# A change to a kernel

A Trainium2 kernel in raw Bass. Each change is traced through the code before it is run; then its result is given, and at the end why.

## The inputs

The reference program's inputs, by name, type and shape:

~~~text
x: float32 [4, 256, 256]
ctx_512: float32 [4, 256, 64]
mask_SxS2_bk1: bool [256, 256]
mask_BxS2_bf0: bool [4, 256]
g_xattn: float32 [2]
g_ffn: float32 [2]
L0_xattn_Wq: float32 [64, 64]
L0_xattn_Wk: float32 [64, 64]
L0_xattn_gamma_raw: float32 []
L0_ffn_gate_up_proj: float32 [4, 256, 512]
L0_ffn_down_proj: float32 [4, 256, 256]
L1_xattn_Wq: float32 [64, 64]
L1_xattn_bq: float32 [64]
L1_xattn_Wk: float32 [64, 64]
L1_xattn_bk: float32 [64]
L1_ffn_gate_w: float32 [256, 64]
L1_ffn_w_gate: float32 [64, 256, 96]
L1_ffn_w_up: float32 [64, 256, 96]
L1_ffn_w_down: float32 [64, 96, 256]
~~~

## The kernel

This version passes the check below. Parts that the changes do not touch are left out, as marked.

~~~python
from contextlib import ExitStack
import concourse.bass as bass
from concourse import mybir
F32 = mybir.dt.float32
U8 = mybir.dt.uint8
BF16 = mybir.dt.bfloat16
F16 = mybir.dt.float16
I32 = mybir.dt.int32
U32 = mybir.dt.uint32
ALU = mybir.AluOpType
ACT = mybir.ActivationFunctionType
P = 128
# ... lines 13 to 15 left out
TOP_K_EXPERTS = 8
# ... lines 17 to 21 left out
PHASES = 2
CAP = 96
W_RING = 21
X_RING = 8
X_FIRST = 12
Y_RING = 8
# ... lines 28 to 33 stand in the diff
LAST_AT = PAIRS_FROM + 3
SUM_FROM = 74
PAIR_FACTOR = 683
PAIR_SHIFT = 11
def gated_layers_kernel(nc, x, ctx_in, mask_ss, mask_bs, g_xattn, g_ffn, wq0, wk0, gamma_raw, gate_up, down,
                        wq1, bq1, wk1, bk1, router_w, w_gate_up, w_down, out):
    B, S, D = x.shape
    C = ctx_in.shape[2]
    NT = B * S // P
    HB = S // P
    NE0, _, GU = gate_up.shape
# ... lines 45 to 47 left out
    T = B * S
# ... lines 49 to 58 left out
    NR = PHASES * NE
    REGION = -(-(T // PHASES) // CAP) * CAP
    NP = NE // 2
    PAIRS = PHASES * NP
    UNITS = 2 * PAIRS
    HT = NT // PHASES
    MAX_OVER = T * TOP_K_EXPERTS // CAP + 1
    def pair_of_experts(p):
        return NP - 1 - p if p < NP else p - NP
    PAIR_ROWS, OVER_ROWS = 2 * CAP, 2 * (REGION - CAP)
    Y_OVER = (-(-(T * TOP_K_EXPERTS) // CAP // 2) * 2 + 2) * CAP
    SPARE = Y_OVER
    X_B = SPARE + PAIR_ROWS
    Y_A = X_B + NP * PAIR_ROWS
    X_OVER = Y_A + NP * PAIR_ROWS
    ROWS = X_OVER + PAIRS * OVER_ROWS
    OVER_KEYS = PAIRS * OVER_ROWS
    def pair_row(p):
        return pair_of_experts(p) * PAIR_ROWS + (0 if p < NP else X_B)
    def y_row(p):
        return pair_of_experts(p) * PAIR_ROWS + (Y_A if p < NP else X_B)
    def w_slot(p):
        return (p if p < NP else NP - 1 - pair_of_experts(p)) % W_RING
    def w_round(p):
        return p // W_RING + 1 if p < NP else len(range(w_slot(p), NP, W_RING)) + (p - NP) // W_RING
    rows_dram = nc.dram_tensor("expert_rows", [ROWS + PAIR_ROWS, D], F32, kind="Internal").ap()
    with ExitStack() as stack:
        def sb(name, shape, dt=F32):
            return stack.enter_context(nc.sbuf_tensor(name, shape, dt))
        def sem(name):
            return stack.enter_context(nc.semaphore(name))
        ident = sb("ident", [P, P])
# ... lines 91 to 104 left out
        mask_s8 = sb("mask_s8", [P, HB, S], U8)
        mask_b8 = sb("mask_b8", [P, B, S], U8)
        pen_s = sb("pen_s", [P, HB, S])
        pen_b = sb("pen_b", [P, B, S])
# ... lines 109 to 122 left out
        base = sb("base", [P, NT, D])
# ... lines 124 to 140 left out
        l_top = sb("l_top", [P, NT, TOP_K_EXPERTS])
# ... lines 142 to 148 left out
        before = sb("before", [P, P], BF16)
# ... lines 150 to 155 left out
        place8 = sb("place8", [P, NT, TOP_K_EXPERTS])
        place_at = sb("place_at", [P, NT, TOP_K_EXPERTS], U32)
        x_rows = sb("x_rows", [P, NT, D])
        empty_rows = sb("empty_rows", [P, 2 * D])
        pick_w = sb("pick_w", [P, NT, TOP_K_EXPERTS])
        n_over = sb("n_over", [P, NR])
        n_over_i = sb("n_over_i", [P, 2, NR], I32)
        over_end = sb("over_end", [P, NR])
        list_scratch = sb("list_scratch", [P, 3, NR])
        row_id = sb("row_id", [P, 1])
        over_base = sb("over_base", [P, NR])
        over_y_row = sb("over_y_row", [P, NR])
        pick_over = sb("pick_over", [P, NT, TOP_K_EXPERTS])
        pick_pair = sb("pick_pair", [P, NT, TOP_K_EXPERTS])
        pick_int = sb("pick_int", [P, NT, TOP_K_EXPERTS], I32)
# ... lines 171 to 176 stand in the diff
        over_list = sb("over_list", [1, 3, P], I32)
        over_total = sb("over_total", [1, 4], I32)
        def flat(home):
            return home[:].rearrange("p t s -> p (t s)")
        WG, WD = 2 * KC * 2 * I1, 2 * D
        wgu_own = sb("wgu", [P, 1, 7 * WG])
        wd_own = sb("wd", [P, 1, 3 * WD])
        homes = [flat(t) for t in (base, adj, sim, xn, pen, y0_t, xs)]
# ... lines 185 to 203 left out
        picked = h0_t[:].rearrange("p n i t -> p (n i t)").rearrange("p (k n) -> p k n", k=TOP_K_EXPERTS)
# ... lines 205 to 217 left out
        picked_part = over_buffer(TOP_K_EXPERTS * NE).rearrange("p (k n) -> p k n", k=TOP_K_EXPERTS)
        psum = stack.enter_context(nc.psum_tensor("psum", [P, N_BANKS, BANK], F32))
        ld = {n: sem("ld_" + n) for n in ("x", "ctx", "w", "bias", "gates", "ms", "mb", "gu", "down", "router")}
        ident_zero, ident_ready = sem("ident_zero"), sem("ident_ready")
        bank_filled = sem("bank_filled")
        evac = {who: sem(who + "_evac") for who in ("act", "dve")}
        tanh_ready = sem("tanh_ready")
        coef_ready = sem("coef_ready")
        dve_step = sem("dve_step")
        pen_step, pen_ready = sem("pen_step"), sem("pen_ready")
        sig_ready, adj_ready = sem("sig_ready"), sem("adj_ready")
        base_ready = sem("base_ready")
        var_ready, rstd_ready, shift_ready = sem("var_ready"), sem("rstd_ready"), sem("shift_ready")
        top8_ready, rest_ready = sem("top8_ready"), sem("rest_ready")
        ab_ready = sem("ab_ready")
        xn_ready = sem("xn_ready")
        h0_ready = sem("h0_ready")
        ebias_ready, exp_ready, dead_ready = sem("ebias_ready"), sem("exp_ready"), sem("dead_ready")
        l_neg_ready, e_ready, rw_ready = sem("l_neg_ready"), sem("e_ready"), sem("rw_ready")
# ... lines 237 to 243 stand in the diff
        y_landed = [sem(f"y_landed{n}") for n in range(Y_RING)]
        xt_filled, xt_copied, gu_filled = sem("xt_filled"), sem("xt_copied"), sem("gu_filled")
        silu1_ready, h_ready, y_filled, y_ready = sem("silu1_ready"), sem("h_ready"), sem("y_filled"), sem("y_ready")
        over_diag_ready, over_list_filled, over_ready = sem("over_diag_ready"), sem("over_list_filled"), sem("over_ready")
        over_x, over_w, over_landed = sem("over_x"), sem("over_w"), sem("over_landed")
        over_xt_filled, over_xt_copied, over_gu_filled = sem("over_xt_filled"), sem("over_xt_copied"), sem("over_gu_filled")
        over_silu_ready, over_h_ready = sem("over_silu_ready"), sem("over_h_ready")
        over_y_filled, over_y_ready, over_begun = sem("over_y_filled"), sem("over_y_ready"), sem("over_begun")
        gather_at_ready, summed = sem("gather_at_ready"), sem("summed")
        gather_landed = [sem(f"gather_landed{n}") for n in range(G_RING)]
        late_landed = [sem(f"late_landed{n}") for n in range(TOP_K_EXPERTS - 1 + HT)]
        pick_pairs_ready, last_turned, last_found, last_row = sem("pick_pairs_ready"), sem("last_turned"), sem("last_found"), sem("last_row")
        late_diag_ready, late_summed = sem("late_diag_ready"), sem("late_summed")
        pairs_ready, y_done = sem("pairs_ready"), sem("y_done")
        stored = sem("stored")
        fills = []
        def add_fill(name, engine):
            fills.append((name, engine))
            return len(fills) - 1
        F_CTX, F_PROJ, F_SIM, F_SCORE = {}, {}, {}, {}
        F_CTX[0] = add_fill("ctx", "act")
        F_W = add_fill("w", "dve")
        F_PROJ[0, 0], F_PROJ[1, 0] = add_fill("q0", "act"), add_fill("k0", "dve")
        F_SIM[0], F_SIM[1] = add_fill("sim", "dve"), add_fill("sim", "act")
        F_CTX[1] = add_fill("ctx", "act")
        F_PROJ[0, 1], F_PROJ[1, 1] = add_fill("q0", "act"), add_fill("k0", "act")
        F_SIM[2], F_SIM[3] = add_fill("sim", "act"), add_fill("sim", "act")
        for w in (2, 3):
            for half in range(2):
                F_PROJ[w, half] = add_fill("proj", "act")
        for b in range(B):
            F_SCORE[b] = add_fill("score", "act")
        F_ADJT, F_XNT, F_YT, F_XNT2, F_LOGIT = {}, {}, {}, {}, {}
        F_GATE, F_UP, F_DOWN = {}, {}, {}
        def add_gate_up_fills(q):
            F_GATE[q], F_UP[q] = add_fill("gate", "act"), add_fill("up", "act")
        def add_down_fill(q):
            F_DOWN[q] = add_fill("down", "act")
        for fill, name, who in ((F_ADJT, "adjt", "dve"), (F_XNT, "xnt", "act")):
            for b in (0, 1):
                fill[b] = add_fill(name, who)
        for q in range(NE0):
            if q == NE0 - 1:
                F_ADJT[2] = add_fill("adjt", "dve")
# ... lines 288 to 291 left out
        F_XNT[2] = add_fill("xnt", "act")
        F_ADJT[3] = add_fill("adjt", "dve")
        F_YT[0], F_YT[1] = add_fill("yt", "dve"), add_fill("yt", "dve")
        F_XNT[3] = add_fill("xnt", "act")
# ... lines 296 to 299 left out
        F_XNT2[0], F_XNT2[1] = add_fill("xnt2", "act"), add_fill("xnt2", "act")
        add_gate_up_fills(2 * NE0 - 1)
        F_LOGIT[0], F_LOGIT[1] = add_fill("logit", "act"), add_fill("logit", "act")
        add_down_fill(2 * NE0 - 2)
        add_down_fill(2 * NE0 - 1)
# ... lines 305 to 310 stand in the diff
        F_LOGIT[3] = add_fill("logit", "act")
        F_RANK[3] = add_fill("rank", "dve")
        F_COUNT = add_fill("count", "dve")
        def emptied(eng, i):
            who = fills[i][1]
            n = sum(1 for f in fills[:i + 1] if f[1] == who)
            eng.wait_ge(evac[who], n)
        def bank(i):
            return psum[:, i % N_BANKS, :]
# ... lines 320 to 322 left out
        def tiles_of(b):
            return range(0, NT) if b is None else range(b * HB, (b + 1) * HB)
        def span(b):
            return slice(tiles_of(b).start, tiles_of(b).stop)
        def xn_t_view(k, b, permuted):
            if permuted:
                return xn_t[:, k].rearrange("p (f e b g) -> p f e b g", f=2, e=NE0, b=B // 2)[:, b // 2, :, b % 2, :]
            return xn_t[:, k, b * S:(b + 1) * S]
        def xn_bank_view(i, k, permuted):
            src = bank(i)[:, k * S:(k + 1) * S]
# ... lines 333 to 336 left out
        def load_over(eng):
            eng.wait_ge(over_ready, 1)
            return eng.value_load(over_total[0:1, 0:1], min_val=1, max_val=MAX_OVER)
        def load_over_entry(eng, n, j, most):
            return eng.value_load(over_list[0:1, n, bass.ds(j, 1)], min_val=0, max_val=most)
        OVER_XT, OVER_Y, OVER_GU = 6, 6, 7
        LATE_BANKS = (0, 1, 6, 7)
        def pick_of(n):
            phase, m = n // (HT * TOP_K_EXPERTS), n % (HT * TOP_K_EXPERTS)
            return phase * HT + m % HT, (TOP_K_EXPERTS - 1 - m // HT)
        PICKS = NT * TOP_K_EXPERTS
        def late_sem(k, t):
            return late_landed[TOP_K_EXPERTS - 1 - k + (t - HT if k == 0 else 0)]
        block = stack.enter_context(nc.Block())
        @block.sync
        def _(sp):
# ... lines 353 to 358 left out
            sp.dma_start(gates[:, 0:2], g_xattn.rearrange("(a n) -> a n", a=1).to_broadcast([P, 2])).then_inc(ld["gates"], 16)
            sp.dma_start(gates[:, 2:4], g_ffn.rearrange("(a n) -> a n", a=1).to_broadcast([P, 2])).then_inc(ld["gates"], 16)
            sp.dma_start(gates[:, 4:5], gamma_raw.to_broadcast([P, 1])).then_inc(ld["gates"], 16)
            sp.dma_start(mask_s8[:], mask_ss.rearrange("(h p) m -> p h m", p=P)).then_inc(ld["ms"], 16)
            sp.dma_start(mask_b8[:].rearrange("p b s -> p (b s)"), mask_bs.rearrange("(a b) s -> a (b s)", a=1).to_broadcast([P, B * S])).then_inc(ld["mb"], 16)
# ... lines 364 to 368 left out
            def load_weights(p):
                if NP <= p < NP + W_RING:
                    return
                n, e = w_slot(p), pair_of_experts(p)
                if p >= NP:
                    sp.wait_ge(y_filled, 2 * (p - W_RING) + 2)
                sp.dma_start(wgu[n].rearrange("p h k n -> p (h k n)"), w_gate_up[e].rearrange("p h n -> p (h n)")).then_inc(w_landed[n], 16)
# ... lines 376 to 383 stand in the diff
                             rows_dram[pair_row(p):pair_row(p) + PAIR_ROWS].rearrange("(p h) d -> p (h d)", h=2)).then_inc(x_landed[n], 16)
            def load_over_weights(pair, half):
                sp.dma_start(over_wgu.rearrange("p k n -> p (k n)"),
                             w_gate_up[bass.ds(pair, 1), :, bass.ds(half, 1)].rearrange("a p h n -> p (a h n)")).then_inc(over_w, 16)
                sp.dma_start(over_wd, w_down[bass.ds(pair, 1), :, bass.ds(half, 1)].rearrange("a p h d -> p (a h d)")).then_inc(over_w, 16)
            def load_over_rows(first):
                sp.dma_start(over_x_row, rows_dram[bass.ds(first, 2 * CAP)].rearrange("(p h) d -> p h d", h=2)[:, 0]).then_inc(over_x, 16)
            def run_over():
                total_over = load_over(sp)
                with sp.Fori(0, total_over) as j:
                    first_next = load_over_entry(sp, 0, j + 1, ROWS - PAIR_ROWS + 1)
                    pair_next = load_over_entry(sp, 1, j + 1, NP - 1)
# ... lines 396 to 405 left out
            emptied(sp, F_SCORE[B - 1])
            for p in range(3, 7):
                load_weights(p)
            sp.wait_ge(var_ready, layernorm_count(1, B - 1))
            for p in range(7, 13):
                load_weights(p)
            sp.wait_ge(bank_filled, F_XNT[B - 1] + 1)
# ... lines 413 to 428 stand in the diff
            for placed in placed_b:
                sp.wait_ge(placed, 16 * HB * TOP_K_EXPERTS)
            load_over_rows(SPARE)
            load_over_weights(0, 0)
            sp.sem_inc(over_landed, 1)
            for p in range(NP - X_RING, NP):
                sp.wait_ge(x_landed[p % X_RING], 16 * (p // X_RING + 1))
            total_over = run_over()
            for q in range(NP, PAIRS):
                p = NP + W_RING + (q - NP) // 2
                if (q - NP) % 2 == 0 and p < PAIRS:
                    load_weights(p)
                sp.wait_ge(y_landed[q % Y_RING], 16 * (q // Y_RING + 1))
                sp.sem_inc(y_done, 1)
            for t in range(NT):
                sp.wait_ge(summed, HT * (TOP_K_EXPERTS - 1) + t + 1)
# ... lines 445 to 448 left out
            sp.sem_inc(over_begun, 1)
        @block.gpsimd
        def _(pool):
            pool.memset(ident[:], 0.0).then_inc(ident_zero, 1)
            pool.wait_ge(ident_zero, 1)
            pool.affine_select(out=ident[:], in_=ident[:], compare_op=ALU.not_equal, fill=1.0, base=0,
                               pattern=[[-1, P]], channel_multiplier=1).then_inc(ident_ready, 1)
            pool.memset(empty_rows[:], 0.0).then_inc(rows_ready, 1)
            pool.memset(minus_half[:], -0.5).then_inc(pen_step, 1)
            pool.memset(zeros[:], 0.0).then_inc(consts_ready, 1)
            pool.memset(ones_b[:], 1.0).then_inc(consts_ready, 1)
            pool.memset(ones_f[:], 1.0).then_inc(consts_ready, 1)
            pool.iota(row_id[:], [[0, 1]], base=0, channel_multiplier=1, allow_small_or_imprecise_dtypes=True).then_inc(consts_ready, 1)
            pool.memset(twos_b[:], 2.0).then_inc(consts_ready, 1)
            pool.iota(over_base[:].rearrange("p (q h) -> p q h", h=2), [[OVER_ROWS // 2, PAIRS], [0, 2]], base=0, channel_multiplier=0, allow_small_or_imprecise_dtypes=True).then_inc(consts_ready, 1)
            for n in range(PHASES):
                for h in range(2):
                    pool.iota(first_row[:, n].rearrange("p (q h) -> p q h", h=2)[:, :, h], [[PAIR_ROWS, NP]], base=OVER_KEYS + 1 + h + (1 - n) * X_B,
                              channel_multiplier=0, allow_small_or_imprecise_dtypes=True).then_inc(consts_ready, 1)
# ... lines 468 to 474 stand in the diff
            pool.tensor_scalar(pen_s[:], mask_s8[:], MASKED, None, ALU.mult).then_inc(pen_step, 1)
            pool.wait_ge(ld["mb"], 16)
            pool.tensor_scalar(pen_b[:], mask_b8[:], MASKED, None, ALU.mult).then_inc(pen_step, 1)
            pool.wait_ge(pen_step, 3)
            for b in range(B):
                for h in range(HB):
                    pool.tensor_tensor(pen[:, b * HB + h], pen_s[:, h], pen_b[:, b], ALU.add).then_inc(pen_ready, 1)
# ... lines 482 to 487 left out
            def up_times_silu(half, experts):
                for e in experts:
                    q = half * NE0 + e
                    emptied(pool, F_UP[q])
                    if q >= 2:
                        pool.wait_ge(bank_filled, F_DOWN[q - 2] + 1)
# ... lines 494 to 498 left out
            pool.tensor_scalar(a_scale[:], rstd[:, 0], coef[:, 2:3], 1.0, ALU.mult, ALU.add).then_inc(ab_ready, 1)
# ... lines 500 to 505 left out
            up_times_silu(1, (0,))
            inverse_deviation(3, 0)
            up_times_silu(1, (1,))
            inverse_deviation(3, 1)
            up_times_silu(1, (2, 3))
# ... lines 511 to 524 stand in the diff
            inverse_deviation(2, 3)
            place_first_half(4, 10)
            inverse_deviation(3, 2)
# ... lines 528 to 539 stand in the diff
                    pool.wait_ge(summed, n - G_RING + 1)
                pool.indirect_dma_start(gathered[:, n % G_RING], None, rows_dram[0:X_OVER],
                                        bass.IndirectOffsetOnAxis(ap=gather_at[:, t, k:k + 1], axis=0)).then_inc(gather_landed[n % G_RING], 16)
            def y_stored(last):
                for p in range(last - Y_RING + 1, last + 1):
                    pool.wait_ge(y_landed[p % Y_RING], 16 * (p // Y_RING + 1))
            total_over = load_over(pool)
            pool.wait_ge(pairs_ready, 1)
            pairs = [pool.value_load(pairs_needed[0:1, n:n + 1], min_val=1, max_val=NP) for n in range(HT * TOP_K_EXPERTS)]
            y_stored(NP - 1)
            pool.wait_ge(over_landed, total_over * 16 + 1)
            pool.sem_inc(over_begun, 1)
            pool.wait_ge(dead_ready, B)
# ... lines 553 to 555 left out
            def gather_late(k):
                for t in range(HT, NT):
                    n = HT * (TOP_K_EXPERTS - 1 - k) + t - HT
                    if n == G_RING:
                        pool.wait_ge(y_filled, 2 * (NP + W_RING))
                    pool.wait_ge(y_done, pairs[(t - HT) * TOP_K_EXPERTS + k])
                    pool.sem_inc(over_begun, 1)
# ... lines 563 to 565 left out
            for k in reversed(range(TOP_K_EXPERTS)):
                gather_late(k)
        @block.tensor
        def _(pe):
            def begin(i):
                if i >= N_BANKS:
                    emptied(pe, i - N_BANKS)
            pe.wait_ge(ident_ready, 1)
            def transpose_ctx(half):
                begin(F_CTX[half])
                for t in range(NT // 2):
                    last = pe.transpose(bank(F_CTX[half])[0:C, t * P:(t + 1) * P], ctx_rows[:, half * (NT // 2) + t, :], ident[:])
                last.then_inc(bank_filled, 1)
            def project(w, half):
                i = F_PROJ[w, half]
                begin(i)
                pe.matmul(bank(i)[0:C, :], w_t[:, w, :], ctx_t[:, half * HALF:(half + 1) * HALF], start=True, stop=True).then_inc(bank_filled, 1)
            def query_times_key(layer, fill, b):
                begin(fill[b])
                for h in range(HB):
                    t = b * HB + h
                    last = pe.matmul(bank(fill[b])[:, h * S:(h + 1) * S], proj_t[:, 2 * layer, t * P:(t + 1) * P],
                                     proj_t[:, 2 * layer + 1, b * S:(b + 1) * S], start=True, stop=True)
                last.then_inc(bank_filled, 1)
# ... lines 590 to 592 left out
            begin(F_W)
            for i in range(4):
                last = pe.transpose(bank(F_W)[0:C, i * C:(i + 1) * C], w_rows[:, i, :], ident[0:C, 0:C])
            last.then_inc(bank_filled, 1)
            emptied(pe, F_W)
            for half in range(2):
                if half:
                    transpose_ctx(half)
                emptied(pe, F_CTX[half])
                for w in (0, 1):
                    project(w, half)
                for w in (0, 1):
                    emptied(pe, F_PROJ[w, half])
# ... lines 606 to 615 left out
            def transpose_adj(b):
                i = F_ADJT[b]
                begin(i)
                pe.wait_ge(adj_ready, HB * (b + 1))
# ... lines 620 to 623 left out
                last.then_inc(bank_filled, 1)
            def transpose_normed(fill, rows, ready, b):
                i = fill[b]
                begin(i)
                pe.wait_ge(ready, HB * (b + 1))
# ... lines 629 to 632 left out
                last.then_inc(bank_filled, 1)
            def expert_down0(q):
# ... lines 635 to 641 left out
                last.then_inc(bank_filled, 1)
            def expert_gate_up0(q):
                half, e = q // NE0, q % NE0
                for part, fill in enumerate((F_GATE[q], F_UP[q])):
                    begin(fill)
                    for ic in range(IC):
                        for k in range(KC):
                            c = part * I0 + ic * P
                            last = pe.matmul(bank(fill)[:, ic * TE:(ic + 1) * TE], gu_w[:, e, k, c:c + P],
                                             xn_t[:, k, half * HALF + e * TE:half * HALF + (e + 1) * TE], start=k == 0, stop=k == KC - 1)
                    last.then_inc(bank_filled, 1)
            def transpose_y0(b):
                emptied(pe, F_DOWN[b // 2 * NE0 + NE0 - 1])
                i = F_YT[b]
                begin(i)
                for h in range(HB):
                    for k in range(KC):
                        t = b * HB + h
                        last = pe.transpose(bank(i)[:, h * D + k * P:h * D + (k + 1) * P],
                                            y0_t[:, k, t * P:(t + 1) * P], ident[:])
                last.then_inc(bank_filled, 1)
            def router_logits(b):
                i = F_LOGIT[b]
                emptied(pe, F_XNT2[b])
                begin(i)
                for h in range(HB):
                    t = b * HB + h
                    for k in range(KC):
                        last = pe.matmul(bank(i)[:, h * NE:(h + 1) * NE], xn_t[:, k, t * P:(t + 1) * P], router[:, k, :],
                                         start=k == 0, stop=k == KC - 1)
                last.then_inc(bank_filled, 1)
# ... lines 673 to 678 left out
            emptied(pe, F_XNT[1])
# ... lines 680 to 691 left out
            emptied(pe, F_XNT[3])
# ... lines 693 to 696 left out
            transpose_normed(F_XNT2, x_rows, x_rows_ready, 0)
            transpose_normed(F_XNT2, x_rows, x_rows_ready, 1)
# ... lines 699 to 704 left out
            def rank_rows(b):
                i = F_RANK[b]
                begin(i)
                pe.wait_ge(chosen_ready, b + 1)
                for h in range(HB):
                    t = b * HB + h
                    at = bank(i)[:, h * NE:(h + 1) * NE]
                    first = t // (NT // PHASES) * (NT // PHASES)
                    for n in range(first, t):
# ... lines 714 to 724 stand in the diff
            rank_rows(2)
            router_logits(3)
            rank_rows(3)
            begin(F_COUNT)
            for t in range(NT):
                phase, n = t // (NT // PHASES), t % (NT // PHASES)
                last = pe.matmul(bank(F_COUNT)[:, (1 - phase) * NE:(2 - phase) * NE], ones_b[:], chosen[:, t, :],
                                 start=n == 0, stop=n == NT // PHASES - 1)
            last.then_inc(bank_filled, 1)
            emptied(pe, F_COUNT)
            emptied(pe, F_LOGIT[B - 1])
            def transpose_slots(u):
# ... lines 737 to 740 left out
                for k in range(KC):
                    last = pe.transpose(psum[:, h, k * CAP:(k + 1) * CAP], x_slots[p % X_RING][:, h, k * P:(k + 1) * P],
                                        ident[0:CAP, 0:CAP])
# ... lines 744 to 764 left out
            def turn_last_pairs():
                pe.wait_ge(pick_pairs_ready, 1)
                pe.transpose(psum[0:HT * TOP_K_EXPERTS, OVER_GU, 0:P], pick_pair[:, HT:NT].rearrange("p t k -> p (t k)"), ident[:]).then_inc(last_turned, 1)
            def last_pairs_row():
                pe.wait_ge(last_found, 1)
                n = HT * TOP_K_EXPERTS
                pe.matmul(psum[0:1, OVER_GU, 0:n], last_pair_of[:], ident[0:n, 0:n], start=True, stop=True).then_inc(last_row, 1)
            def run_over(total_over):
                with pe.Fori(0, total_over) as j:
                    pe.wait_ge(over_x, j * 16 + 16)
                    pe.wait_ge(over_y_ready, j + 1)
                    pe.sem_inc(over_begun, 1)
                    for k in range(KC):
                        last = pe.transpose(psum[:, OVER_XT, k * CAP:(k + 1) * CAP], over_x_row[:, k * P:(k + 1) * P], ident[0:CAP, 0:CAP])
# ... lines 779 to 781 left out
                    pe.sem_inc(over_begun, 1)
# ... lines 783 to 788 left out
                    pe.sem_inc(over_begun, 1)
# ... lines 790 to 809 left out
            for n in range(PICKS // 2):
                t, k = pick_of(PICKS // 2 + n)
                pe.wait_ge(late_diag_ready, n + 1)
                pe.wait_ge(late_sem(k, t), 16 if k == 0 else 16 * HT)
# ... lines 814 to 818 left out
        def _(act):
            def filled(i):
                act.wait_ge(bank_filled, i + 1)
            def copy_ctx(half):
                filled(F_CTX[half])
                act.copy(ctx_t[:, half * HALF:(half + 1) * HALF], bank(F_CTX[half])[0:C, :]).then_inc(evac["act"], 1)
            def copy_projection(w, half):
# ... lines 826 to 828 left out
                if w < 2:
                    act.copy(dst, bank(i)[0:C, :]).then_inc(evac["act"], 1)
                else:
                    act.activation(dst, bank(i)[0:C, :], ACT.Identity, bias=bias1[:, w - 2:w - 1]).then_inc(evac["act"], 1)
            def copy_scaled(dst, fill, b, scale):
                filled(fill[b])
                act.mul(dst[:, span(b)].rearrange("p h s -> p (h s)"), bank(fill[b]), scale).then_inc(evac["act"], 1)
            def clear_rows():
                act.wait_ge(rows_ready, 1)
                regions = rows_dram[0:Y_A].rearrange("(e p h) d -> p e (h d)", p=CAP, h=2)
                act.dma_start(regions, empty_rows[0:CAP].rearrange("p (a n) -> p a n", a=1).to_broadcast(list(regions.shape))).then_inc(rows_cleared, 16)
# ... lines 840 to 862 left out
            for t in range(NT):
                act.activation(base[:, t], xs[:, t], ACT.Identity, bias=a_shift[:, t:t + 1], scale=a_scale[:, t:t + 1]).then_inc(base_ready, 1)
# ... lines 865 to 869 left out
            def evacuate_xnt(fill, permuted, b):
# ... lines 871 to 873 left out
                last.then_inc(evac["act"], 1)
            def evacuate_down(q):
# ... lines 876 to 880 left out
                last.then_inc(evac["act"], 1)
            def silu_and_up0(q):
# ... lines 883 to 885 left out
                act.activation(silu0[:, q % 2], bank(F_GATE[q])[:, 0:IC * TE], ACT.Silu).then_inc(evac["act"], 1)
                filled(F_UP[q])
                act.copy(up0[:, q % 2], bank(F_UP[q])[:, 0:IC * TE]).then_inc(evac["act"], 1)
# ... lines 889 to 893 left out
            def copy_logits(b):
                filled(F_LOGIT[b])
                act.copy(logits[:, span(b)].rearrange("p h n -> p (h n)"), bank(F_LOGIT[b])[:, 0:HB * NE]).then_inc(evac["act"], 1)
# ... lines 897 to 953 left out
            act.wait_ge(chosen_ready, B)
# ... lines 955 to 966 left out
            def run_over(total_over):
                act.sem_inc(over_y_ready, 1)
# ... lines 969 to 974 left out
            def store_y(p):
                n = p % Y_RING
                act.wait_ge(y_ready, 2 * p + 2)
                act.dma_start(rows_dram[y_row(p):y_row(p) + PAIR_ROWS].rearrange("(p h) d -> p (h d)", h=2),
                              y_slots[n].rearrange("p h d -> p (h d)")).then_inc(y_landed[n], 16)
            def load_rows(p):
# ... lines 981 to 987 stand in the diff
                act.wait_ge(xt_filled, 2 * (p - X_RING) + 2)
                act.dma_start(x_slots[n].rearrange("p h d -> p (h d)"),
                              rows_dram[pair_row(p):pair_row(p) + PAIR_ROWS].rearrange("(p h) d -> p (h d)", h=2)).then_inc(x_landed[n], 16)
            for u in range(UNITS):
                if u == TOTAL_AT:
# ... lines 993 to 998 left out
                if u % 2:
                    if X_FIRST <= u // 2 + X_RING < PAIRS:
# ... lines 1001 to 1007 left out
            for n in range(PICKS // 2):
                t, k = pick_of(PICKS // 2 + n)
                act.activation(late_diag[:, n], ident[:], ACT.Copy, scale=pick_w[:, t, k:k + 1]).then_inc(late_diag_ready, 1)
        @block.vector
        def _(dve):
            steps = [0]
            def link(ins):
                steps[0] += 1
                ins.then_inc(dve_step, 1)
                dve.wait_ge(dve_step, steps[0])
            def filled(i):
                dve.wait_ge(bank_filled, i + 1)
            def statistics(n, b):
# ... lines 1021 to 1028 left out
                dve.tensor_scalar(var_eps[:, n, both], mv[:, n, both, 1], EPS, None, ALU.add).then_inc(var_ready, 1)
            filled(F_W)
            dve.tensor_copy(w_t[:].rearrange("p w c -> p (w c)"), bank(F_W)[0:C, 0:4 * C]).then_inc(evac["dve"], 1)
            filled(F_PROJ[1, 0])
            dve.tensor_copy(proj_t[:, 1, 0:HALF], bank(F_PROJ[1, 0])[0:C, :]).then_inc(evac["dve"], 1)
            filled(F_SIM[0])
            dve.tensor_scalar(sim[:, 0:HB, :].rearrange("p h s -> p (h s)"), bank(F_SIM[0]), SIM_SCALE, None,
                              ALU.mult).then_inc(evac["dve"], 1)
            def keep_top(b):
                emptied(dve, F_SIM[b])
                tiles = range(b * HB, (b + 1) * HB)
                for r in range(ROUNDS):
                    for t in tiles:
                        if r:
                            dve.wait_ge(rest_ready, t % HB + 1 + HB * ((ROUNDS - 1) * b + r - 1))
                        dve.max(top8[:, t, r], (work if r else sim)[:, t]).then_inc(top8_ready, 1)
                    if r < ROUNDS - 1:
                        for t in tiles:
                            dve.wait_ge(top8_ready, t % HB + 1 + HB * (ROUNDS * b + r))
                            dve.match_replace(work[:, t], top8[:, t, r], (work if r else sim)[:, t], REMOVED).then_inc(rest_ready, 1)
                dve.wait_ge(top8_ready, HB * ROUNDS * (b + 1))
                dve.wait_ge(sig_ready, b + 1)
                for t in tiles:
                    kth = top8[:, t, (TOPK - 1) // 8, (TOPK - 1) % 8:(TOPK - 1) % 8 + 1]
                    dve.scalar_tensor_tensor(out=adj[:, t], in0=sim[:, t], scalar=kth, in1=adj[:, t], op0=ALU.is_ge,
# ... lines 1054 to 1061 left out
            def mix_adjacencies(b):
                two = span(b)
                filled(F_ADJT[b])
                dve.tensor_tensor(adj[:, two].rearrange("p h s -> p (h s)"), adj[:, two].rearrange("p h s -> p (h s)"),
                                  bank(F_ADJT[b]), ALU.add).then_inc(evac["dve"], 1)
                emptied(dve, F_ADJT[b])
                dve.wait_ge(base_ready, HB * (b + 1))
                link(dve.scalar_tensor_tensor(out=xs[:, two], in0=adj[:, two], scalar=coef[:, 1:2], in1=base[:, two],
                                              op0=ALU.mult, op1=ALU.add))
            def add_layer0(b):
                filled(F_YT[b])
                dve.scalar_tensor_tensor(out=xs[:, span(b)].rearrange("p h s -> p (h s)"), in0=bank(F_YT[b]),
                                         scalar=tg[:, 2:3], in1=xs[:, span(b)].rearrange("p h s -> p (h s)"),
                                         op0=ALU.mult, op1=ALU.add).then_inc(evac["dve"], 1)
                emptied(dve, F_YT[b])
            def masked_scores(b):
# ... lines 1078 to 1083 left out
                for t in tiles:
                    last = dve.tensor_tensor_reduce(out=work[:, t], in0=work[:, t], in1=pen[:, t], scale=1.0, scalar=FLOOR,
                                                    op0=ALU.add, op1=ALU.max, accum_out=row_max[:, t:t + 1])
# ... lines 1087 to 1090 left out
            def add_softmax(b):
# ... lines 1092 to 1099 left out
                for t in tiles:
                    last = dve.scalar_tensor_tensor(out=xs[:, t], in0=work[:, t], scalar=inv_sum[:, t:t + 1], in1=xs[:, t],
                                                    op0=ALU.mult, op1=ALU.add)
                link(last)
                dve.sem_inc(dead_ready, 1)
            def choose_experts(b):
                tiles, both = tiles_of(b), span(b)
                emptied(dve, F_LOGIT[b])
# ... lines 1108 to 1110 left out
                dve.tensor_scalar(l_neg[:, both], l_top[:, both, 0], -1.0, None, ALU.mult).then_inc(l_neg_ready, 1)
                for t in tiles:
                    last = dve.match_replace(logits_left[:, t], l_top[:, t], logits[:, t], REMOVED)
                link(last)
                dve.tensor_scalar(chosen[:, both], logits_left[:, both], REMOVED / 2, None, ALU.is_lt).then_inc(chosen_ready, 1)
# ... lines 1116 to 1122 stand in the diff
                                         in1=over_step[:, 1 - b // 2].rearrange("p (a e) -> p a e", a=1).to_broadcast([P, HB, NE]),
                                         op0=ALU.is_ge, op1=ALU.mult)
                dve.tensor_tensor(place[:, both], ranks,
                                  first_row[:, 1 - b // 2].rearrange("p (a e) -> p a e", a=1).to_broadcast([P, HB, NE]), ALU.add).then_inc(evac["dve"], 1)
                emptied(dve, F_RANK[b])
                link(dve.tensor_tensor(place[:, both], place[:, both], rw[:, both], ALU.add))
                link(dve.tensor_tensor(place[:, both], place[:, both], chosen[:, both], ALU.mult))
                for t in tiles:
                    last = dve.max(place8[:, t], place[:, t])
                link(last)
# ... lines 1133 to 1138 stand in the diff
                statistics(1, b)
            keep_top(2)
            mix_adjacencies(2)
            statistics(1, 2)
            keep_top(3)
# ... lines 1144 to 1149 left out
            emptied(dve, F_SCORE[B - 1])
# ... lines 1151 to 1154 left out
                statistics(3, b)
            choose_experts(0)
            choose_experts(1)
            place_rows(0)
            place_rows(1)
# ... lines 1160 to 1170 stand in the diff
            place_rows(3)
            filled(F_COUNT)
            dve.tensor_scalar(n_over[:], bank(F_COUNT)[:, 0:NR], 1.0, -1.0, ALU.max, ALU.add).then_inc(evac["dve"], 1)
            emptied(dve, F_COUNT)
            def list_over(step):
                region, chunk, later, second, pair, first = (over_of[:, n:n + 1] for n in range(6))
# ... lines 1177 to 1179 left out
                elif step == 1:
                    link(dve.tensor_copy(n_over[:], n_over_i[:, 1]))
                    link(dve.tensor_scalar(n_over[:, 0:1], n_over[:, 0:1], 1.0, None, ALU.add))
                elif step == 2:
                    link(dve.tensor_tensor_scan(over_end[:], n_over[:], zeros[:], 0.0, ALU.add, ALU.add))
                elif step == 3:
                    dve.tensor_copy(over_total[0:1, 0:1], over_end[0:1, NR - 1:NR])
                    link(dve.tensor_scalar(list_scratch[:, 0], over_end[:], row_id[:], 0.0, ALU.is_le, ALU.add, accum_out=region))
                elif step == 4:
                    link(dve.scalar_tensor_tensor(out=list_scratch[:, 1], in0=over_end[:], scalar=row_id[:], in1=n_over[:],
                                                  op0=ALU.is_le, op1=ALU.mult, accum_out=chunk))
                    link(dve.tensor_scalar(region, region, float(NR - 1), None, ALU.min))
                elif step == 5:
                    link(dve.tensor_tensor(chunk, row_id[:], chunk, ALU.subtract))
                    link(dve.tensor_scalar(later, region, 0.0, None, ALU.is_gt))
                    link(dve.tensor_tensor(chunk, chunk, later, ALU.add))
                elif step == 6:
                    link(dve.tensor_tensor(later, over_end[:, NR - 1:NR], row_id[:], ALU.is_gt))
                    link(dve.tensor_tensor(chunk, chunk, later, ALU.mult))
                    link(dve.tensor_copy(over_of_i[:, 0:1], region))
                    link(dve.tensor_scalar(over_of_i[:, 1:2], over_of_i[:, 0:1], 1, None, ALU.arith_shift_right))
                elif step == 7:
                    link(dve.tensor_copy(pair, over_of_i[:, 1:2]))
                    link(dve.scalar_tensor_tensor(out=second, in0=pair, scalar=-2.0, in1=region, op0=ALU.mult, op1=ALU.add))
                    link(dve.tensor_scalar(first, pair, float(OVER_ROWS), float(X_OVER - PAIR_ROWS - SPARE), ALU.mult, ALU.add))
                    link(dve.scalar_tensor_tensor(out=first, in0=chunk, scalar=float(PAIR_ROWS), in1=first, op0=ALU.mult, op1=ALU.add))
                elif step == 8:
                    link(dve.scalar_tensor_tensor(out=first, in0=chunk, scalar=0.0, in1=first, op0=ALU.is_gt, op1=ALU.mult))
                    link(dve.scalar_tensor_tensor(out=first, in0=first, scalar=float(SPARE), in1=second, op0=ALU.add, op1=ALU.add))
                    link(dve.tensor_scalar(later, pair, float(NP), -float(NP), ALU.is_ge, ALU.mult))
                    link(dve.tensor_tensor(pair, pair, later, ALU.add))
                elif step == 9:
                    dve.tensor_scalar(over_diag[:, 0], ident[:], first, None, ALU.mult)
                    dve.tensor_scalar(over_diag[:, 1], ident[:], pair, None, ALU.mult)
                    dve.tensor_scalar(over_diag[:, 2], ident[:], second, None, ALU.mult).then_inc(over_diag_ready, 1)
                elif step == 12:
                    dve.wait_ge(over_list_filled, 1)
                    link(dve.tensor_copy(over_list[:].rearrange("p n j -> p (n j)"), psum[0:1, OVER_GU, 0:3 * P]))
                    dve.sem_inc(over_ready, 1)
# ... lines 1219 to 1221 left out
                elif step == 11:
                    link(dve.tensor_scalar(over_y_row[:, 0:1], over_y_row[:, 0:1], float(CAP), None, ALU.add))
            def router_weights(b, step):
# ... lines 1225 to 1235 left out
                else:
                    dve.tensor_tensor(rw[:, both], e_val[:, both], e_scale[:, both].rearrange("p (t a) -> p t a", a=1).to_broadcast([P, HB, NE]),
# ... lines 1238 to 1252 left out
            def find_pairs(step):
# ... lines 1254 to 1261 left out
                elif step == 5:
                    dve.wait_ge(last_turned, 1)
                    dve.tensor_reduce(last_pair_of[:], psum[0:HT * TOP_K_EXPERTS, OVER_GU, 0:P], mybir.AxisListType.X, ALU.max).then_inc(last_found, 1)
                elif step == 9:
                    dve.wait_ge(last_row, 1)
                    dve.tensor_scalar(pairs_needed[:], psum[0:1, OVER_GU, 0:HT * TOP_K_EXPERTS], 1.0 - X_B // PAIR_ROWS, 1.0, ALU.add, ALU.max).then_inc(pairs_ready, 1)
            def find_y_rows(phase, step):
# ... lines 1269 to 1280 left out
                else:
                    dve.tensor_tensor(gather_at[:, tiles], main, over, ALU.add).then_inc(gather_at_ready, 1)
            def add_pick(n):
# ... lines 1284 to 1286 left out
                dve.scalar_tensor_tensor(out=x3[:, t], in0=gathered[:, n % G_RING], scalar=pick_w[:, t, k:k + 1], in1=x3[:, t],
                                         op0=ALU.mult, op1=ALU.add).then_inc(summed, 1)
# ... lines 1289 to 1332 left out
            for t in range(HT, NT):
                dve.wait_ge(late_summed, t - HT + 1)
                dve.tensor_tensor(x3[:, t], psum[:, LATE_BANKS[t - HT], 0:D], x3[:, t], ALU.add).then_inc(summed, 1)
# ... lines 1336 to 1366 left out
~~~

## The check

Each version is built for the chip and then run in the instruction-level simulator with its race detector on. The run must end, and the outputs must be finite and agree with the reference within bounds. A version can fail by a data race, a semaphore race, a deadlock, NaN or inf, wrong values, a read of memory that it has not written, or a refusal by the build. The simulator fills memory that was never written with NaN and refuses most reads of bytes that still belong to an earlier tile. The race detector takes semaphore waits and drains, with what follows from them, as order. Queue order serves between TensorE's matmuls and transposes, except in the row-tile case below; on another engine it does not order a compute instruction's write after an earlier compute instruction's read, whatever the distance. It also counts as data races, when nothing orders them, two engines on one PSUM bank and 32-partition quadrant, reads included; two matmuls from different row tiles of one tiling mode into one bank and quadrant; and two Pool instructions in which different Q7 cores both read or both write the same 16 partitions, the cores being counted from each operand's start partition. A wait on an engine's compute instruction covers its earlier compute instructions. Most reads of SBUF or PSUM bytes last written under another tensor's name are refused, padding included.

## Change 1, to the kernel above

~~~diff
--- before.py
+++ after.py
@@ -28,6 +28,7 @@
 G_RING = 8
 OVER_AFTER = 30
 TOTAL_AT = 20
+SCATTERS_BACK = 3
 LIST_FROM = 1
 LIST_AT = 8
 PAIRS_FROM = 11
@@ -171,6 +172,9 @@
         gather_at = sb("gather_at", [P, NT, TOP_K_EXPERTS], U32)
         last_pair_of = sb("last_pair_of", [HT * TOP_K_EXPERTS, 1])
         pairs_needed = sb("pairs_needed", [1, HT * TOP_K_EXPERTS], I32)
+        last_key = sb("last_key", [HT * TOP_K_EXPERTS, 1])
+        pair_keys = sb("pair_keys", [1, X_FIRST, TOP_K_EXPERTS - 1])
+        picks_needed = sb("picks_needed", [1, X_FIRST], I32)
         over_of = sb("over_of", [P, 8])
         over_of_i = sb("over_of_i", [P, 2], I32)
         over_diag = sb("over_diag", [P, 3, P])
@@ -237,7 +241,9 @@
         consts_ready, rows_ready, rows_cleared = sem("consts_ready"), sem("rows_ready"), sem("rows_cleared")
         x3_ready, x_rows_ready = sem("x3_ready"), sem("x_rows_ready")
         chosen_ready, place_ready = sem("chosen_ready"), sem("place_ready")
-        placed_a = [sem(f"placed_a{g}") for g in range(TOP_K_EXPERTS // 2)]
+        placed_a = [sem(f"placed_a{k}") for k in range(TOP_K_EXPERTS)]
+        picks_done = sem("picks_done")
+        order_found, order_row, picks_known = sem("order_found"), sem("order_row"), sem("picks_known")
         placed_b = [sem(f"placed_b{b}") for b in range(B // 2)]
         x_landed = [sem(f"x_landed{n}") for n in range(X_RING)]
         w_landed = [sem(f"w_landed{n}") for n in range(W_RING)]
@@ -305,6 +311,7 @@
         F_RANK = {}
         F_RANK[0], F_RANK[1] = add_fill("rank", "dve"), add_fill("rank", "dve")
         F_YT[2], F_YT[3] = add_fill("yt", "dve"), add_fill("yt", "dve")
+        F_ORDER = [add_fill("order", "dve") for _ in range(2)]
         F_XNT2[2], F_LOGIT[2] = add_fill("xnt2", "act"), add_fill("logit", "act")
         F_XNT2[3] = add_fill("xnt2", "act")
         F_RANK[2] = add_fill("rank", "dve")
@@ -376,8 +383,13 @@
                 sp.dma_start(wd[n].rearrange("p h d -> p (h d)"), w_down[e].rearrange("p h d -> p (h d)")).then_inc(w_landed[n], 16)
             def load_first_rows(p):
                 n = p % X_RING
-                if p < TOP_K_EXPERTS // 2:
-                    sp.wait_ge(placed_a[p], 16 * 2 * HT)
+                if p == 0:
+                    sp.wait_ge(picks_done, 2)
+                else:
+                    if p == 1:
+                        sp.wait_ge(picks_known, 1)
+                    sp.wait_ge(picks_done, sp.value_load(picks_needed[0:1, p:p + 1], min_val=1, max_val=TOP_K_EXPERTS))
+                    sp.sem_inc(over_begun, 1)
                 if p >= X_RING:
                     sp.wait_ge(xt_filled, 2 * (p - X_RING) + 2)
                 sp.dma_start(x_slots[n].rearrange("p h d -> p (h d)"),
@@ -413,16 +425,18 @@
             for p in range(13, 15):
                 load_weights(p)
             sp.wait_ge(bank_filled, F_UP[2 * NE0 - 1] + 1)
-            for p in range(X_FIRST):
-                load_first_rows(p)
             sp.wait_ge(bank_filled, F_YT[B - 1] + 1)
             sp.wait_ge(ebias_ready, NT)
             for p in range(15, 19):
                 load_weights(p)
+            for p in range(4):
+                load_first_rows(p)
             sp.wait_ge(x3_ready, NT)
             sp.wait_ge(x_rows_ready, NT)
             for p in range(19, W_RING):
                 load_weights(p)
+            for p in range(4, X_FIRST):
+                load_first_rows(p)
             for p in range(W_RING, NP):
                 sp.wait_ge(y_filled, 2 * (2 * (p - W_RING) + 1))
                 load_weights(p)
@@ -468,7 +482,9 @@
                 pool.iota(over_step[:, n].rearrange("p (q h) -> p q h", h=2), [[OVER_ROWS - PAIR_ROWS, NP], [0, 2]],
                           base=n * NP * OVER_ROWS - PAIR_ROWS - OVER_KEYS - (1 - n) * X_B,
                           channel_multiplier=0, allow_small_or_imprecise_dtypes=True).then_inc(consts_ready, 1)
-            pool.wait_ge(consts_ready, 12)
+            pool.iota(pair_keys[:], [[-PAIR_ROWS, X_FIRST], [0, TOP_K_EXPERTS - 1]], base=OVER_KEYS + 1 + (NP - 1) * PAIR_ROWS,
+                      channel_multiplier=0, allow_small_or_imprecise_dtypes=True).then_inc(consts_ready, 1)
+            pool.wait_ge(consts_ready, 13)
             pool.affine_select(out=before[:], in_=twos_b[:], compare_op=ALU.is_gt, fill=0.0, base=0,
                                pattern=[[1, P]], channel_multiplier=-1).then_inc(consts_ready, 1)
             pool.wait_ge(ld["ms"], 16)
@@ -511,14 +527,20 @@
             def scatter(t, k, placed):
                 pool.indirect_dma_start(rows_dram, bass.IndirectOffsetOnAxis(ap=place_at[:, t, k:k + 1], axis=0),
                                         x_rows[:, t, :], None).then_inc(placed, 16)
+            def picks_landed(n):
+                k = (n - SCATTERS_BACK) // HT
+                if n >= SCATTERS_BACK and (n - SCATTERS_BACK) % HT == HT - 1 and k < TOP_K_EXPERTS:
+                    pool.wait_ge(placed_a[k], 16 * HT)
+                    pool.sem_inc(picks_done, 1)
             def place_first_half(placed_from, placed_to):
                 for n in range(placed_from, placed_to):
-                    g, t, k = n // (2 * HT), n // 2 % HT, 2 * (n // (2 * HT)) + n % 2
-                    if n < 2 * HT and n % (2 * HB) == 0:
+                    t, k = n % HT, n // HT
+                    if n < HT and n % HB == 0:
                         pool.wait_ge(rows_cleared, 16)
-                        pool.wait_ge(place_ready, n // (2 * HB) + 1)
-                        pool.wait_ge(x_rows_ready, HB * (n // (2 * HB) + 1))
-                    scatter(t, k, placed_a[g])
+                        pool.wait_ge(place_ready, n // HB + 1)
+                        pool.wait_ge(x_rows_ready, HB * (n // HB + 1))
+                    scatter(t, k, placed_a[k])
+                    picks_landed(n)
             place_first_half(0, 2)
             inverse_deviation(2, 2)
             place_first_half(2, 4)
@@ -528,12 +550,15 @@
             place_first_half(10, 13)
             inverse_deviation(3, 3)
             place_first_half(13, HT * TOP_K_EXPERTS)
+            scattered = HT * TOP_K_EXPERTS
             for b in (2, 3):
                 pool.wait_ge(place_ready, b + 1)
                 pool.wait_ge(x_rows_ready, HB * (b + 1))
                 for t in tiles_of(b):
                     for k in range(TOP_K_EXPERTS):
                         scatter(t, k, placed_b[b - B // 2])
+                        picks_landed(scattered)
+                        scattered += 1
             def gather(n):
                 t, k = pick_of(n)
                 if n >= G_RING:
@@ -714,11 +739,18 @@
                         pe.matmul(at, twos_b[:], chosen[:, n, :], start=n == first, stop=False)
                     last = pe.matmul(at, before[:], chosen[:, t, :], start=t == first, stop=True)
                 last.then_inc(bank_filled, 1)
-            pe.wait_ge(consts_ready, 13)
+            pe.wait_ge(consts_ready, 14)
             rank_rows(0)
             rank_rows(1)
             transpose_y0(2)
             transpose_y0(3)
+            begin(F_ORDER[0])
+            pe.wait_ge(place_ready, B // 2)
+            pe.transpose(bank(F_ORDER[0])[0:HT * TOP_K_EXPERTS, 0:P], place8[:, 0:HT].rearrange("p t k -> p (t k)"), ident[:]).then_inc(bank_filled, 1)
+            begin(F_ORDER[1])
+            pe.wait_ge(order_found, 1)
+            pe.matmul(bank(F_ORDER[1])[0:1, 0:HT * TOP_K_EXPERTS], last_key[:], ident[0:HT * TOP_K_EXPERTS, 0:HT * TOP_K_EXPERTS],
+                      start=True, stop=True).then_inc(bank_filled, 1)
             transpose_normed(F_XNT2, x_rows, x_rows_ready, 2)
             router_logits(2)
             transpose_normed(F_XNT2, x_rows, x_rows_ready, 3)
@@ -981,7 +1013,7 @@
                 n = p % X_RING
                 if p == X_FIRST:
                     for placed in placed_a:
-                        act.wait_ge(placed, 16 * 2 * HT)
+                        act.wait_ge(placed, 16 * HT)
                 if p == NP:
                     for placed in placed_b:
                         act.wait_ge(placed, 16 * HB * TOP_K_EXPERTS)
@@ -1116,7 +1148,7 @@
             def place_rows(b):
                 tiles, both = tiles_of(b), span(b)
                 dve.wait_ge(chosen_ready, b + 1)
-                dve.wait_ge(consts_ready, 13)
+                dve.wait_ge(consts_ready, 14)
                 filled(F_RANK[b])
                 ranks = bank(F_RANK[b])[:, 0:HB * NE].rearrange("p (h e) -> p h e", h=HB)
                 dve.scalar_tensor_tensor(out=rw[:, both], in0=ranks, scalar=float(PAIR_ROWS),
@@ -1133,6 +1165,16 @@
                 link(dve.tensor_scalar(pick_over[:, both], place8[:, both], float(OVER_KEYS), float(ROWS), ALU.is_le, ALU.mult))
                 dve.scalar_tensor_tensor(out=place_at[:, both], in0=place8[:, both], scalar=-1.0 - OVER_KEYS, in1=pick_over[:, both],
                                          op0=ALU.add, op1=ALU.add).then_inc(place_ready, 1)
+            def count_picks():
+                farthest, later = over_of[0:1, 0:TOP_K_EXPERTS], list_scratch[0:1, 0, 0:X_FIRST * (TOP_K_EXPERTS - 1)].rearrange("p (n k) -> p n k", n=X_FIRST)
+                filled(F_ORDER[1])
+                dve.tensor_reduce(farthest, bank(F_ORDER[1])[0:1, 0:HT * TOP_K_EXPERTS].rearrange("p (t k) -> p k t", t=HT),
+                                  mybir.AxisListType.X, ALU.max).then_inc(evac["dve"], 1)
+                emptied(dve, F_ORDER[1])
+                link(dve.tensor_tensor(later, farthest[:, 1:].rearrange("p (a k) -> p a k", a=1).to_broadcast([1, X_FIRST, TOP_K_EXPERTS - 1]),
+                                       pair_keys[:], ALU.is_ge))
+                link(dve.tensor_reduce(list_scratch[0:1, 1, 0:X_FIRST], later, mybir.AxisListType.X, ALU.add))
+                dve.tensor_scalar(picks_needed[:], list_scratch[0:1, 1, 0:X_FIRST], 1.0, None, ALU.add).then_inc(picks_known, 1)
             keep_top(1)
             for b in (0, 1):
                 mix_adjacencies(b)
@@ -1160,11 +1202,15 @@
             for b in (2, 3):
                 add_layer0(b)
                 statistics(2, b)
+            filled(F_ORDER[0])
+            dve.tensor_reduce(last_key[:], bank(F_ORDER[0])[0:HT * TOP_K_EXPERTS, 0:P], mybir.AxisListType.X, ALU.max).then_inc(evac["dve"], 1)
+            dve.sem_inc(order_found, 1)
             masked_scores(2)
             masked_scores(3)
             for b in (2, 3):
                 add_softmax(b)
                 statistics(3, b)
+            count_picks()
             choose_experts(2)
             place_rows(2)
             choose_experts(3)
~~~

### Trace

1. Hunks, in order.
 - `SCATTERS_BACK = 3`; new SBUF `last_key` [32,1], `pair_keys` [1,12,7], `picks_needed` [1,12] I32.
 - Semaphores: `placed_a` becomes eight, one per pick; `picks_done`, `order_found`, `order_row`, `picks_known` are new.
 - Two fills `F_ORDER`, evacuated by dve, stand after `F_YT[3]`, so later banks move by two.
 - SP: `load_first_rows` waits on `picks_done`; its calls move into 0..3 and 4..11.
 - Pool: one more iota; `consts_ready` threshold 12→13 (13→14 on PE and DVE); the first half's scatter order is pick-major; `picks_landed`.
 - PE: a transpose of `place8` and a matmul on `last_key`.
 - ACT: `placed_a` threshold 16*HT.
 - DVE: a reduce into `last_key`, `sem_inc(order_found)`, `count_picks`.

2. Sizes. B=4 follows from the loops over b, and HB=2, HT=4, NT=8 fit the code's indexing (`(2, 3)`, `late_landed`). Growth in SBUF is about 4+336+48 bytes per partition; the total cannot be formed. Semaphores grow by eight; the printed names come to roughly 150.

3. Do the fill counts still match? With a = `F_XNT2[0]`: GATE7 a+2, UP7 a+3, LOGIT0 a+4, LOGIT1 a+5, DOWN6 a+6, DOWN7 a+7, RANK0 a+8, RANK1 a+9, YT2 a+10, YT3 a+11, ORDER0 a+12, ORDER1 a+13, XNT2[2] a+14, LOGIT2 a+15, XNT2[3] a+16, RANK2 a+17, LOGIT3 a+18, RANK3 a+19, COUNT a+20. PE issues in that order: YT3, ORDER0, ORDER1, XNT2[2]. DVE evacuates YT2, YT3, ORDER0, then ORDER1 in `count_picks()`, then RANK2. Both orders agree with the list, so `filled` and `emptied` count right.

4. Can `begin` close a cycle? ORDER0 needs LOGIT0 emptied, ORDER1 LOGIT1, XNT2[2] DOWN6, XNT2[3] RANK0, RANK2 RANK1, COUNT ORDER0. All of these are evacuated earlier. The fixed banks used later come after `emptied(pe, F_COUNT)` and `emptied(pe, F_LOGIT[B - 1])`, the last fill of each evacuator. No PSUM conflict arises from the shift.

5. Does PE's stop on `order_found` block DVE? DVE passes `add_layer0(2)` and `add_layer0(3)`, whose YT fills PE issued earlier, then `filled(F_ORDER[0])`. PE needs `place_ready` 2, given by `place_rows(0)` and `place_rows(1)` before that. The increment follows, PE goes on, and `count_picks` finds ORDER1 filled. There is no cycle.

6. Constants. The pool's old wait of 12 covered twelve increments; the iota on `pair_keys` makes 13 and the `affine_select` 14. PE and DVE wait 14, and `place_rows(0)` has taken that wait before `count_picks` reads `pair_keys`. That access closes.

7. Scatter order. n=0: t=0, k=0; n=3: t=3, k=0; n=4: t=0, k=1; n=31: t=3, k=7. The gate at n=0 asks `place_ready` 1 and `x_rows_ready` 2; at n=2 it asks 2 and 4. Tiles 2 and 3 are first used at n=2, so the gate suits.
 `picks_landed`: n=6 gives k=0, and scatters 0..3 have been issued; n=30 gives k=6; n=34 gives k=7, reached in the second half where `scattered` runs from 32. Each `placed_a[k]` receives 4 increments of 16, and `pool.wait_ge(placed_a[k], 16 * HT)` asks for all 64. No partial count is used. ACT's new threshold is the same 64.

8. SP waits. p=0 waits `picks_done` 2: pair 0 is pair NP-1 with the highest rows, a token has at most two picks there, and `dve.max` sorts keys descending, so they are picks 0 and 1. For p≥1 the count is 1 plus the picks k≥1 whose largest key reaches `OVER_KEYS + 1 + (NP - 1 - p) * PAIR_ROWS`. First-half rows take `first_row[:, 1]`, whose base has no X_B, so the limits agree. The values fit 1..8.
 Could SP hang at p=1..3 for a count of 8? That needs n=34, so `place_rows(2)`, which depends on XNT2[2] and the router. The weight loads 19 and 20 behind it are for expert pairs, needed only later. It ends.

9. `count_picks` operands. The `farthest` reduce reads PSUM on one partition and is followed by `emptied(dve, F_ORDER[1])`. The comparison and the sum are linked, and `picks_known` hangs on the write of `picks_needed` itself. `list_scratch` and `over_of` are rewritten later in `list_over` behind many links, and a wait on a later DVE instruction covers those reads. 84 columns need NR≥84; NP exceeds W_RING=21, though NE's line is left out. The operands look legal.

10. `last_key`. Who orders its write before PE's read? DVE: `dve.tensor_reduce(last_key[:], ...).then_inc(evac["dve"], 1)`, then at once `dve.sem_inc(order_found, 1)`. PE: `begin(F_ORDER[1])`, `pe.wait_ge(order_found, 1)`, `pe.matmul(..., last_key[:], ...)`.
 The increment is a separate instruction. The Trainium skill, under PSUM, says semaphore operations run on the sequencer, which waits only for earlier instructions to be dispatched, so such an increment may fire while the engine instruction is still running.
 Could another wait of PE cover the reduce? `begin(F_ORDER[1])` waits for evac of LOGIT1, an ACT fill. There is no `emptied(pe, F_ORDER[0])` before the matmul. DVE itself has no `emptied(dve, F_ORDER[0])` and no `link` between the two lines. `add_softmax` does `link(last)` before `dve.sem_inc(dead_ready, 1)`, and step 12 of `list_over` links before `over_ready`; here the wait is absent. So the SBUF read of `last_key` by PE is unordered with DVE's write.

11. Does the wait-covers-earlier rule rescue it? That rule speaks of a wait on an engine's compute instruction. By the skill the increment is no completion of the datapath, so it does not carry the reduce. This is the remaining doubt, since the builder's `sem_inc` is not printed. If PE wins, it reads unwritten bytes of `last_key` (NaN), a consequence of the same missing order.

12. Remaining places. PE's read of `place8[:, 0:HT]` follows `place_ready` 2, and later `place_rows` calls write other tiles. SP reads of `rows_dram` follow `picks_done`, incremented by pool after its own wait. `order_row` is unused.

13. Weighing: counts, banks, scatter order and operands close. The one open access is PE's matmul on `last_key` against DVE's `tensor_reduce`, ordered only by a sequencer increment that does not wait for it. The forecast is a data race on `last_key`.

Verdict before the run: it fails with a data race (chance of passing: 14 in 100).

### Result

The version read memory that it had not written, or went out of bounds.

~~~text
RuntimeError: Attempt to read data for sbuf tensor last_key (id: 88) accessed memory that's uninitialized
~~~

## Trying a fix

Step 10 names this fault: `last_key` is uninitialized when PE's `F_ORDER[1]` matmul reads it, because `dve.sem_inc(order_found, 1)` does not wait for the `tensor_reduce`. A repair can supply the reduce's completion before that increment; its existing `evac["dve"]` increment serves, through `emptied(dve, F_ORDER[0])`.

~~~diff
--- before.py
+++ after.py
@@ -1205,4 +1205,5 @@
             filled(F_ORDER[0])
             dve.tensor_reduce(last_key[:], bank(F_ORDER[0])[0:HT * TOP_K_EXPERTS, 0:P], mybir.AxisListType.X, ALU.max).then_inc(evac["dve"], 1)
+            emptied(dve, F_ORDER[0])
             dve.sem_inc(order_found, 1)
             masked_scores(2)
~~~

DVE now raises `order_found` only once the reduce has written all 32 partitions of `last_key`, so PE's wait carries the write. The wait's count is reached by earlier DVE evacuations and the reduce itself, so no cycle arises, and no memory or semaphore is added. The remaining risk is a fault hidden behind the stop: a race between SP's early row loads and the later scatters, or the dynamic `picks_done` waits. The printed counts and key limits support both. Chance of passing: 82 in 100.

The patched version passed the check.

The pass confirms that the reduce's completion was the missing order. No run shows what a chip does with the patched version. The patch cures the fault. DVE now stands at the wait before `masked_scores(2)`; a wait by PE on `evac["dve"]` would order the read too without that stop. The semaphore `order_row` is still unused and could go.

## Why change 1 failed

The deciding rule comes from the Trainium skill's PSUM page: the sequencer executes semaphore operations once earlier engine instructions are dispatched, not completed. Before the change neither the buffer nor this handoff existed; the older handoffs of this form, in `add_softmax` and in step 12 of `list_over`, link first.

By the same rule a chip could be harmed: PE could read stale bytes, and `picks_needed` could then be too small, letting SP load rows before their scatters land. Not run.

The trace in hindsight. Step 10 found the pair and the missing order, and step 11 rightly refused the rescue. Step 11 also named the read of unwritten bytes. The slip is in step 13, whose forecast and verdict name a data race without asking which of the two the check meets first.

The matmul's operand is a new tensor with a single write, so a read ahead of that write finds memory never written, and the check refuses it. The step missing was to play the early increment forward. PE issues the transpose, `begin(F_ORDER[1])` waits only for an ACT fill, and PE can therefore already stand at `pe.wait_ge(order_found, 1)` when the increment fires. The reduce may still be running then, and the message shows that the matmul's read came before its write.

No second fault was named, and the pass of the patched version showed none. Steps 3, 7 and 8, on the fill order, the scatter counts and the waits of SP, hold.

To carry over, when a new buffer is handed to another engine through a standalone `sem_inc`, check whether the increment hangs on the writing instruction or follows a wait for it or a drain, or whether the reader waits for that write in another way; if none of these holds, that write is the buffer's first and a read of a kind that the check refuses, such as this matmul's, runs ahead of it, expect an uninitialised read ahead of a race report.
